# Two half-step mixture-of-experts passes around a gated scan mixer, per batch

A Trainium2 kernel in raw Bass, and a series of changes to it. Each change is traced through the code, then its result is given.

Four batches stay resident in `xt` and go through eight expert passes: passes 0 to 3 are followed by a mixer (convolution, decay scan, gate) for that batch, and passes 4 to 7 end in the store to `out`. With `F` = 512 a pass has `SLOTS` = 8 slots, `NT` is 8 and `PERIOD` is 16; each engine runs its own loop over `step`, and `mixer_at`, `before_pass` and `after_pass` place each stage at an offset within or beyond a period. The tensor engine computes `up` into `hid_ps` and accumulates `down` into `y_ps`, while all other matmuls and transposes share `aux_ps`, where `take_aux` makes each writer wait for the previous result's reader. Every dependence between engines is a semaphore with cumulative counts: SP loads the two chosen experts, the pool scales their second weights, the scalar engine evaluates functions, and the vector engine does statistics, routing and scans.

## The inputs

The reference program's inputs, by name, type and shape:

~~~text
L0_attn_x: float32 [4, 1024, 128]
L0_attn_norm_scale: float32 [128]
L0_attn_conv_w: float32 [128, 1, 4]
L0_attn_conv_b: float32 [128]
L0_attn_in_proj_w: float32 [128, 384]
L0_attn_dt_bias: float32 [128]
L0_attn_head_mix: float32 [16, 16]
L0_attn_out_proj_w: float32 [128, 128]
L0_ffn_gate_w: float32 [128, 8]
L0_ffn_w1: float32 [8, 128, 512]
L0_ffn_b1: float32 [8, 512]
L0_ffn_w2: float32 [8, 512, 128]
L0_ffn_b2: float32 [8, 128]
~~~

## The kernel

This version passes the check below.

~~~python
from contextlib import ExitStack
import concourse.bass as bass
from concourse import mybir
ALU = mybir.AluOpType
ACT = mybir.ActivationFunctionType
F32 = mybir.dt.float32
F32R = mybir.dt.float32r
U32 = mybir.dt.uint32
AX_X = mybir.AxisListType.X
P = 128
HALF = 512
CHUNK = 32
LN_EPS, RMS_EPS = 1e-5, 1e-6
XN_MAX = 60000.0
DT_MIN, DT_MAX = 0.001, 2.0
DECAY_MAX, CUM_DECAY_MAX = 20.0, 80.0
POST = 3
MIX_NORM = 10
MIX_DT, MIX_V, MIX_VS, MIX_GATE = 15, 17, 18, 21
MIX_HEADS = 26
MIX_OUT = 28
PRE_NORM, PRE_ROUTE = 2, 4
def macaron_kernel(nc, x, wpack, gate_w, proj, vecs, rope, out):
    B, N, D = x.shape
    E = gate_w.shape[1]
    F = (wpack.shape[2] - 1) // (2 + 1 / P)
    F = int(round(F))
    FT = F // P
    NT = N // P
    NCH = N // CHUNK
    TOP = 2
    SLOTS = TOP * FT
    PASSES = 2 * B
    PACK = wpack.shape[2]
    B1_AT, W2_AT, B2_AT = F, F + FT, 2 * F + FT
    HBUF = 4
    assert D == P and N == 2 * HALF and PACK == 2 * F + FT + 1
    H = vecs.shape[1] - 4 - 3
    DH = D // H
    with ExitStack() as ctx:
        def sb(name, shape, dt=F32):
            return ctx.enter_context(nc.sbuf_tensor(name, shape, dt))
        def sem(name):
            return ctx.enter_context(nc.semaphore(name))
        hid_ps = ctx.enter_context(nc.psum_tensor("hid_ps", [P, 2, N], F32))
        y_ps = ctx.enter_context(nc.psum_tensor("y_ps", [P, N], F32))
        aux_ps = ctx.enter_context(nc.psum_tensor("aux_ps", [P, N], F32))
        xt = sb("xt", [P, B, NT, D])
        ident = sb("ident", [P, P])
        ones = sb("ones", [P, P])
        neg_half = sb("neg_half", [P, 2, NT])
        gate_sb = sb("gate_sb", [P, E])
        proj_sb = sb("proj_sb", [P, 5, P])
        vec_sb = sb("vec_sb", [P, 7 + H])
        conv_w, conv_b = vec_sb[:, 0:4], vec_sb[:, 4:5]
        dt_bias, norm_scale, mix_col = vec_sb[:, 5:6], vec_sb[:, 6:7], vec_sb[:, 7:7 + H]
        rope_sb = sb("rope_sb", [P, 2, N])
        head_eye = sb("head_eye", [P, DH])
        mix_sb = sb("mix_sb", [P, H, DH])
        in_chunk = sb("in_chunk", [P, N])
        cum_cap = sb("cum_cap", [P, NCH])
        w_sb = sb("w_sb", [P, 2, TOP, PACK])
        f_stat = sb("f_stat", [P, NT, 6])
        f_mv = sb("f_mv", [P, NT, 2])
        f_ve = sb("f_ve", [P, NT])
        f_rstd = sb("f_rstd", [P, NT])
        f_tok = sb("f_tok", [P, NT, D])
        z_hi, z_lo = sb("z_hi", [P, 2, N], F32R), sb("z_lo", [P, 2, N], F32R)
        w1_hi, w1_lo = sb("w1_hi", [P, 2, TOP, F], F32R), sb("w1_lo", [P, 2, TOP, F], F32R)
        zsum = sb("zsum", [P, 1])
        zsum_wide = sb("zsum_wide", [P, P])
        logit = sb("logit", [P, E])
        top_v = sb("top_v", [P, 8])
        top_i = sb("top_i", [P, 8], U32)
        top_d = sb("top_d", [P, 1])
        top_t = sb("top_t", [P, 1])
        coef = sb("coef", [P, 2, TOP])
        bias2a = sb("bias2a", [P, 1])
        bias2 = sb("bias2", [P, 2, 1])
        hid = sb("hid", [P, HBUF, N])
        yt = sb("yt", [P, N])
        m_stat = sb("m_stat", [P, NT, 6])
        m_mv = sb("m_mv", [P, NT, 2])
        m_var = sb("m_var", [P, 2, NT])
        m_inv = sb("m_inv", [P, 2, NT])
        m_h = sb("m_h", [P, NT, D])
        m_tok = sb("m_tok", [P, NT, D])
        PAD = 3
        xs = sb("xs", [P, PAD + N])
        xc = sb("xc", [P, N])
        xc_tanh = sb("xc_tanh", [P, N])
        silu = sb("silu", [P, N])
        dt_e = sb("dt_e", [P, N])
        dt_raw = sb("dt_raw", [P, N])
        dt_t = sb("dt_t", [P, N])
        decay = sb("decay", [P, N])
        dstep = sb("dstep", [P, N])
        alpha = sb("alpha", [P, N])
        small = sb("small", [P, 2, NCH])
        small_e = sb("small_e", [P, 2, NCH])
        cumd = sb("cumd", [P, NCH])
        ncd = sb("ncd", [P, NCH])
        carry = sb("carry", [P, NCH])
        carry_p = sb("carry_p", [P, NCH])
        va = sb("va", [P, N])
        vb = sb("vb", [P, N])
        vr = sb("vr", [P, N])
        u = sb("u", [P, N])
        local = sb("local", [P, N])
        final = sb("final", [P, N])
        gate_t = sb("gate_t", [P, N])
        gated = sb("gated", [P, N])
        def first_of(t):
            return t[:, :].rearrange("p (c t) -> p c t", t=CHUNK)[:, :, 0]
        def last_of(t):
            return t[:, :].rearrange("p (c t) -> p c t", t=CHUNK)[:, :, CHUNK - 1]
        x_in = [sem(f"x_in{b}") for b in range(B)]
        x_in_tail = sem("x_in_tail")
        proj_in, rope_in, small_in, vecs_in = sem("proj_in"), sem("rope_in"), sem("small_in"), sem("vecs_in")
        w1_in = [sem(f"w1_in{i}") for i in range(2)]
        w2_in = [sem(f"w2_in{i}") for i in range(2)]
        out_done = sem("out_done")
        made_ident, made_const, made_proj, made_mix = (
            sem("made_ident"), sem("made_const"), sem("made_proj"), sem("made_mix"))
        f_stats_step, f_aggr_done = sem("f_stats_step"), sem("f_aggr_done")
        f_var_eps, f_rstd_done, f_norm_done = sem("f_var_eps"), sem("f_rstd_done"), sem("f_norm_done")
        f_turned, zt_ready, zsum_ready, zwide_ready = (
            sem("f_turned"), sem("zt_ready"), sem("zsum_ready"), sem("zwide_ready"))
        logits_up, logits_read, top_ready = sem("logits_up"), sem("logits_read"), sem("top_ready")
        index_ready, diff_ready, tanh_ready, coef_ready = (
            sem("index_ready"), sem("diff_ready"), sem("tanh_ready"), sem("coef_ready"))
        zlo_ready, w1_hi_ready, w1_lo_ready = sem("zlo_ready"), sem("w1_hi_ready"), sem("w1_lo_ready")
        bias2a_ready, bias2_ready, w2_scaled = sem("bias2a_ready"), sem("bias2_ready"), sem("w2_scaled")
        hid_up, hid_ready, hid_used = sem("hid_up"), sem("hid_ready"), sem("hid_used")
        yt_ready, y_turned, x_updated = sem("yt_ready"), sem("y_turned"), sem("x_updated")
        m_stats_step, m_aggr_done, m_pool_step = sem("m_stats_step"), sem("m_aggr_done"), sem("m_pool_step")
        m_h_done, m_norm_done, x_plus_h = sem("m_h_done"), sem("m_norm_done"), sem("x_plus_h")
        m_turned, xs_ready, xs_clipped, conv_step = (
            sem("m_turned"), sem("xs_ready"), sem("xs_clipped"), sem("conv_step"))
        silu_tanh, silu_done = sem("silu_tanh"), sem("silu_done")
        dt_up, dt_exp, dt_ln, dt_done = sem("dt_up"), sem("dt_exp"), sem("dt_ln"), sem("dt_done")
        decay_sum, decay_done, dstep_done, first_done = (
            sem("decay_sum"), sem("decay_done"), sem("dstep_done"), sem("first_done"))
        cumd_done, ncd_done, small_done = sem("cumd_done"), sem("ncd_done"), sem("small_done")
        alpha_exp, small_exp, alpha_done = sem("alpha_exp"), sem("small_exp"), sem("alpha_done")
        v_up, v_cos, vs_up, v_sin, v_rot, u_ready = (
            sem("v_up"), sem("v_cos"), sem("vs_up"), sem("v_sin"), sem("v_rot"), sem("u_ready"))
        local_done, carry_done, carry_scaled, u_seeded, final_done = (
            sem("local_done"), sem("carry_done"), sem("carry_scaled"), sem("u_seeded"), sem("final_done"))
        gate_up, gate_tanh, heads_up, gated_done, out_up, x_mixed = (
            sem("gate_up"), sem("gate_tanh"), sem("heads_up"), sem("gated_done"), sem("out_up"), sem("x_mixed"))
        PERIOD = 2 * SLOTS
        LAST = PASSES * PERIOD + POST + 2
        def after_pass(step, offset):
            q, r = divmod(step - offset, PERIOD)
            return [q - 1] if r == 0 and 1 <= q <= PASSES else []
        def mixer_at(step, offset):
            return [b for b in after_pass(step, offset) if b < B]
        def before_pass(step, offset):
            q, r = divmod(step - offset, PERIOD)
            return [q + 1] if r == 0 and 0 <= q < PASSES - 1 else []
        def up_at(step):
            return [step // 2] if step % 2 == 0 and step // 2 < PASSES * SLOTS else []
        def down_at(step):
            return [step // 2 - 1] if step % 2 == 1 and 1 <= step // 2 <= PASSES * SLOTS else []
        block = ctx.enter_context(nc.Block())
        @block.sync
        def _(sp):
            def load_x(b):
                sp.dma_start(xt[:, b, :, :], x[b].rearrange("(t p) d -> p t d", p=P)).then_inc(x_in[b], 16)
            def load_experts(q):
                if q >= 2:
                    sp.wait_ge(hid_used, SLOTS * (q - 1))
                    sp.wait_ge(bias2_ready, q - 1)
                sp.wait_ge(index_ready, q + 1)
                src = []
                for k in range(TOP):
                    e = sp.value_load(top_i[0:1, k:k + 1], min_val=0, max_val=E - 1)
                    src.append(wpack[bass.ds(e, 1), :, :].rearrange("e p n -> p (e n)"))
                    sp.dma_start(w_sb[:, q % 2, k, 0:W2_AT], src[k][:, 0:W2_AT]).then_inc(w1_in[q % 2], 16)
                for k in range(TOP):
                    sp.dma_start(w_sb[:, q % 2, k, W2_AT:], src[k][:, W2_AT:]).then_inc(w2_in[q % 2], 16)
            x0 = x[0].rearrange("(t p) d -> p t d", p=P)
            sp.dma_start(xt[:, 0, 0:NT // 2, :], x0[:, 0:NT // 2, :]).then_inc(x_in[0], 16)
            sp.dma_start(gate_sb[:, :], gate_w).then_inc(small_in, 16)
            load_x(1)
            load_experts(0)
            load_x(2)
            load_x(3)
            for step in range(LAST):
                for q in after_pass(step, POST + 1):
                    if q >= B:
                        sp.wait_ge(x_updated, q + 1)
                        sp.dma_start(out[q - B].rearrange("(t p) d -> p t d", p=P),
                                     xt[:, q - B, :, :]).then_inc(out_done, 16)
                for q in before_pass(step, PRE_ROUTE):
                    load_experts(q)
            sp.wait_ge(out_done, 16 * B)
        @block.gpsimd
        def _(pool):
            pool.dma_start(proj_sb[:, :, :], proj.rearrange("p (k n) -> p k n", n=P)).then_inc(proj_in, 16)
            pool.dma_start(rope_sb[:, :, :], rope.rearrange("k p n -> p k n")).then_inc(rope_in, 16)
            nc.gpsimd.memset(ident[:, :], 0.0).then_inc(made_ident, 1)
            pool.wait_ge(made_ident, 1)
            nc.gpsimd.affine_select(out=ident[:, :], in_=ident[:, :], compare_op=ALU.not_equal, fill=1.0,
                                    base=0, pattern=[[-1, P]], channel_multiplier=1).then_inc(made_ident, 1)
            nc.gpsimd.memset(neg_half[:, :, :], -0.5).then_inc(made_const, 1)
            nc.gpsimd.memset(ones[:, :], 1.0).then_inc(made_const, 1)
            nc.gpsimd.memset(xs[:, 0:PAD], 0.0).then_inc(made_const, 1)
            nc.gpsimd.memset(dstep[:, 0:1], 0.0).then_inc(made_const, 1)
            nc.gpsimd.memset(small[:, 1, 0:1], 0.0).then_inc(made_const, 1)
            nc.gpsimd.memset(cum_cap[:, :], CUM_DECAY_MAX).then_inc(made_const, 1)
            def pass_rstd(q):
                pool.wait_ge(f_aggr_done, NT * (q + 1))
                if q:
                    pool.wait_ge(f_norm_done, NT * q)
                nc.gpsimd.tensor_scalar(f_ve[:, :], f_mv[:, :, 1], LN_EPS, None, ALU.add).then_inc(f_var_eps, 1)
                pool.wait_ge(f_var_eps, q + 1)
                nc.gpsimd.tensor_tensor(f_rstd[:, :], f_ve[:, :], neg_half[:, 0, :], ALU.pow).then_inc(f_rstd_done, 1)
            def scale_w2(q):
                pool.wait_ge(w2_in[q % 2], 16 * TOP * (q // 2 + 1))
                pool.wait_ge(coef_ready, TOP * (q + 1))
                for k in range(TOP):
                    w2 = w_sb[:, q % 2, k, W2_AT:W2_AT + F]
                    nc.gpsimd.tensor_scalar(w2, w2, coef[:, q % 2, k:k + 1], None, ALU.mult).then_inc(w2_scaled, 1)
            def mixer_rms(b):
                pool.wait_ge(m_aggr_done, NT * (b + 1))
                if b:
                    pool.wait_ge(m_h_done, NT * b)
                nc.gpsimd.tensor_scalar(m_var[:, 0, :], m_mv[:, :, 1], LN_EPS, None, ALU.add).then_inc(m_pool_step, 1)
                nc.gpsimd.tensor_scalar(m_var[:, 1, :], m_mv[:, :, 1], 1.0 + RMS_EPS, LN_EPS * RMS_EPS,
                                        ALU.mult, ALU.add).then_inc(m_pool_step, 1)
                pool.wait_ge(m_pool_step, 3 * b + 2)
                nc.gpsimd.tensor_tensor(m_inv[:, :, :], m_var[:, :, :], neg_half[:, :, :],
                                        ALU.pow).then_inc(m_pool_step, 1)
            def mixer_residual(b):
                pool.wait_ge(m_h_done, NT * (b + 1))
                xb = xt[:, b, :, :]
                nc.gpsimd.tensor_tensor(xb, xb, m_h[:, :, :], ALU.add).then_inc(x_plus_h, 1)
            pool.wait_ge(made_const, 2)
            pass_rstd(0)
            nc.gpsimd.memset(in_chunk[:, :], 1.0).then_inc(made_const, 1)
            pool.wait_ge(made_const, 7)
            nc.gpsimd.memset(first_of(in_chunk), 0.0).then_inc(made_const, 1)
            scale_w2(0)
            for step in range(LAST):
                for q in before_pass(step, 0):
                    pass_rstd(q)
                for b in mixer_at(step, POST):
                    mixer_rms(b)
                for b in mixer_at(step, POST + 4):
                    mixer_residual(b)
                for q in before_pass(step, PRE_ROUTE + 3):
                    scale_w2(q)
        @block.scalar
        def _(act):
            def turn_z(q):
                act.wait_ge(f_turned, q + 1)
                if q >= 2:
                    act.wait_ge(hid_up, SLOTS * (q - 1))
                if q:
                    act.wait_ge(zwide_ready, q)
                nc.scalar.activation(z_hi[:, q % 2, :], aux_ps[:, :], ACT.Copy,
                                     accum_out=zsum[:, :]).then_inc(zt_ready, 1)
            def top_tanh(q):
                act.wait_ge(diff_ready, q + 1)
                nc.scalar.activation(top_t[:, :], top_d[:, :], ACT.Tanh, scale=0.5 / N).then_inc(tanh_ready, 1)
            def split_w1(q):
                act.wait_ge(w1_in[q % 2], 16 * TOP * (q // 2 + 1))
                if q >= 2:
                    act.wait_ge(hid_up, SLOTS * (q - 1))
                for k in range(TOP):
                    nc.scalar.activation(w1_hi[:, q % 2, k, :], w_sb[:, q % 2, k, 0:F],
                                         ACT.Copy).then_inc(w1_hi_ready, 1)
            def gelu(slot):
                q, t = divmod(slot, SLOTS)
                act.wait_ge(hid_up, slot + 1)
                if slot >= HBUF:
                    act.wait_ge(hid_used, slot - HBUF + 1)
                k, f = divmod(t, FT)
                bias = w_sb[:, q % 2, k, B1_AT + f:B1_AT + f + 1]
                nc.scalar.activation(hid[:, slot % HBUF, :], hid_ps[:, slot % 2, :], ACT.Gelu,
                                     bias=bias).then_inc(hid_ready, 1)
            def pass_out(q):
                act.wait_ge(hid_used, SLOTS * (q + 1))
                act.wait_ge(bias2_ready, q + 1)
                if q:
                    act.wait_ge(y_turned, q)
                nc.scalar.activation(yt[:, :], y_ps[:, :], ACT.Identity,
                                     bias=bias2[:, q % 2, :]).then_inc(yt_ready, 1)
            def mixer_scale(b):
                act.wait_ge(m_turned, b + 1)
                if b:
                    act.wait_ge(conv_step, 4 * b)
                nc.scalar.activation(xs[:, PAD:], aux_ps[:, :], ACT.Copy, scale=norm_scale).then_inc(xs_ready, 1)
            def mixer_silu(b):
                act.wait_ge(conv_step, 4 * (b + 1))
                if b:
                    act.wait_ge(silu_done, b)
                nc.scalar.activation(xc_tanh[:, :], xc[:, :], ACT.Tanh, scale=0.5).then_inc(silu_tanh, 1)
            def mixer_dt(b):
                act.wait_ge(dt_up, b + 1)
                if b:
                    act.wait_ge(dt_done, b)
                nc.scalar.preload_act_table_set("natural_log_exp_and_others")
                nc.scalar.activation(dt_e[:, :], aux_ps[:, :], ACT.Exp, bias=dt_bias).then_inc(dt_exp, 1)
                act.wait_ge(dt_exp, b + 1)
                nc.scalar.activation(dt_raw[:, :], dt_e[:, :], ACT.Ln, bias=1.0).then_inc(dt_ln, 1)
            def mixer_decay(b):
                act.wait_ge(dstep_done, b + 1)
                if b:
                    act.wait_ge(final_done, b)
                nc.scalar.preload_act_table_set("natural_log_exp_and_others")
                nc.scalar.activation(alpha[:, :], dstep[:, :], ACT.Exp).then_inc(alpha_exp, 1)
                act.wait_ge(small_done, b + 1)
                nc.scalar.activation(small_e[:, :, :], small[:, :, :], ACT.Exp).then_inc(small_exp, 1)
            def mixer_gate(b):
                act.wait_ge(gate_up, b + 1)
                if b:
                    act.wait_ge(gated_done, b)
                nc.scalar.activation(gate_t[:, :], aux_ps[:, :], ACT.Tanh, scale=0.5).then_inc(gate_tanh, 1)
            x0 = x[0].rearrange("(t p) d -> p t d", p=P)
            act.dma_start(xt[:, 0, NT // 2:, :], x0[:, NT // 2:, :]).then_inc(x_in_tail, 16)
            act.dma_start(vec_sb[:, :], vecs).then_inc(vecs_in, 16)
            turn_z(0)
            top_tanh(0)
            split_w1(0)
            act.wait_ge(vecs_in, 16)
            act.wait_ge(made_const, 6)
            for step in range(LAST):
                for b in mixer_at(step, MIX_DT - 1):
                    mixer_silu(b)
                for slot in up_at(step):
                    gelu(slot)
                for q in after_pass(step, 1):
                    pass_out(q)
                for q in before_pass(step, PRE_NORM):
                    turn_z(q)
                for q in before_pass(step, PRE_ROUTE):
                    top_tanh(q)
                for q in before_pass(step, PRE_ROUTE + 3):
                    split_w1(q)
                for b in mixer_at(step, MIX_NORM):
                    mixer_scale(b)
                for b in mixer_at(step, MIX_DT):
                    mixer_dt(b)
                for b in mixer_at(step, MIX_V + 3):
                    mixer_decay(b)
                for b in mixer_at(step, MIX_GATE):
                    mixer_gate(b)
        @block.tensor
        def _(pe):
            def up(slot):
                q, t = divmod(slot, SLOTS)
                k, f = divmod(t, FT)
                if f == 0:
                    pe.wait_ge(w1_hi_ready, TOP * q + k + 1)
                    pe.wait_ge(w1_lo_ready, TOP * q + k + 1)
                if t == 0:
                    pe.wait_ge(zt_ready, q + 1)
                    pe.wait_ge(zlo_ready, q + 1)
                if slot >= 2:
                    pe.wait_ge(hid_ready, slot - 1)
                rows = slice(f * P, (f + 1) * P)
                hi, lo = w1_hi[:, q % 2, k, rows], w1_lo[:, q % 2, k, rows]
                for w, z, first, end in ((hi, z_hi, True, False), (hi, z_lo, False, False), (lo, z_hi, False, True)):
                    for h in range(2):
                        cols = slice(h * HALF, (h + 1) * HALF)
                        last = nc.tensor.matmul(hid_ps[:, slot % 2, cols], w, z[:, q % 2, cols],
                                                start=first, stop=end)
                last.then_inc(hid_up, 1)
            def down(slot):
                q, t = divmod(slot, SLOTS)
                k, f = divmod(t, FT)
                pe.wait_ge(hid_ready, slot + 1)
                if t == 0:
                    pe.wait_ge(w2_scaled, TOP * (q + 1))
                    if q:
                        pe.wait_ge(yt_ready, q)
                w2 = w_sb[:, q % 2, k, W2_AT + f * P:W2_AT + (f + 1) * P]
                for h in range(2):
                    cols = slice(h * HALF, (h + 1) * HALF)
                    last = nc.tensor.matmul(y_ps[:, cols], w2, hid[:, slot % HBUF, cols],
                                            start=t == 0, stop=t == SLOTS - 1)
                last.then_inc(hid_used, 1)
            reader = []
            def take_aux(*next_reader):
                if reader:
                    pe.wait_ge(*reader.pop())
                reader.append(next_reader)
            def turn(tiles):
                for t in range(NT):
                    last = nc.tensor.transpose(aux_ps[:, t * P:(t + 1) * P], tiles(t), ident[:, :])
                return last
            def project(w, src):
                for h in range(2):
                    cols = slice(h * HALF, (h + 1) * HALF)
                    last = nc.tensor.matmul(aux_ps[:, cols], w, src[:, cols], start=True, stop=True)
                return last
            def pre_norm(q):
                pe.wait_ge(f_norm_done, NT * (q + 1))
                take_aux(zlo_ready, q + 1)
                turn(lambda t: f_tok[:, t, :]).then_inc(f_turned, 1)
            def pre_route(q):
                pe.wait_ge(zwide_ready, q + 1)
                take_aux(logits_read, q + 1)
                nc.tensor.matmul(aux_ps[:, 0:E], zsum_wide[:, :], gate_sb[:, :],
                                 start=True, stop=True).then_inc(logits_up, 1)
            def post(q):
                pe.wait_ge(yt_ready, q + 1)
                take_aux(x_updated, q + 1)
                turn(lambda t: yt[:, t * P:(t + 1) * P]).then_inc(y_turned, 1)
            def mixer_norm(b):
                pe.wait_ge(m_norm_done, NT * (b + 1))
                take_aux(xs_ready, b + 1)
                turn(lambda t: m_tok[:, t, :]).then_inc(m_turned, 1)
            def mixer_dt(b):
                pe.wait_ge(silu_done, b + 1)
                if b == 0:
                    pe.wait_ge(made_proj, 1)
                take_aux(dt_exp, b + 1)
                project(proj_sb[:, 0, :], silu).then_inc(dt_up, 1)
            def mixer_v(b):
                take_aux(v_cos, b + 1)
                project(proj_sb[:, 1, :], silu).then_inc(v_up, 1)
            def mixer_vs(b):
                take_aux(v_sin, b + 1)
                project(proj_sb[:, 2, :], silu).then_inc(vs_up, 1)
            def mixer_gate(b):
                take_aux(gate_tanh, b + 1)
                project(proj_sb[:, 3, :], silu).then_inc(gate_up, 1)
            def mixer_heads(b):
                pe.wait_ge(final_done, b + 1)
                if b == 0:
                    pe.wait_ge(made_mix, H)
                take_aux(gated_done, b + 1)
                project(mix_sb[:, :, :].rearrange("p m d -> p (m d)"), final).then_inc(heads_up, 1)
            def mixer_out(b):
                pe.wait_ge(gated_done, b + 1)
                take_aux(x_mixed, b + 1)
                for t in range(NT):
                    cols = slice(t * P, (t + 1) * P)
                    last = nc.tensor.matmul(aux_ps[:, cols], gated[:, cols], proj_sb[:, 4, :],
                                            start=True, stop=True)
                last.then_inc(out_up, 1)
            pe.wait_ge(made_ident, 2)
            pre_norm(0)
            pe.wait_ge(small_in, 16)
            pre_route(0)
            for step in range(LAST):
                for slot in up_at(step):
                    up(slot)
                for slot in down_at(step):
                    down(slot)
                for q in after_pass(step, POST):
                    post(q)
                for q in before_pass(step, PRE_NORM):
                    pre_norm(q)
                for q in before_pass(step, PRE_ROUTE):
                    pre_route(q)
                for b in mixer_at(step, MIX_NORM):
                    mixer_norm(b)
                for b in mixer_at(step, MIX_DT):
                    mixer_dt(b)
                for b in mixer_at(step, MIX_V):
                    mixer_v(b)
                for b in mixer_at(step, MIX_VS):
                    mixer_vs(b)
                for b in mixer_at(step, MIX_GATE):
                    mixer_gate(b)
                for b in mixer_at(step, MIX_HEADS):
                    mixer_heads(b)
                for b in mixer_at(step, MIX_OUT):
                    mixer_out(b)
        @block.vector
        def _(dve):
            V = nc.vector
            def pass_stats(q):
                b = q % B
                if q < B:
                    dve.wait_ge(x_in[b], 16)
                else:
                    dve.wait_ge(x_mixed, b + 1)
                if q:
                    dve.wait_ge(f_rstd_done, q)
                for t in range(NT):
                    if q == 0 and t == NT // 2:
                        dve.wait_ge(x_in_tail, 16)
                    V.bn_stats(f_stat[:, t, :], xt[:, b, t, :]).then_inc(f_stats_step, 1)
                for t in range(NT):
                    dve.wait_ge(f_stats_step, NT * q + t + 1)
                    V.bn_aggr(f_mv[:, t, :], f_stat[:, t, :]).then_inc(f_aggr_done, 1)
            def pass_normalise(q):
                dve.wait_ge(f_rstd_done, q + 1)
                if q:
                    dve.wait_ge(f_turned, q)
                dve.wait_ge(f_aggr_done, NT * (q + 1))
                for t in range(NT):
                    V.tensor_scalar(f_tok[:, t, :], xt[:, q % B, t, :], f_mv[:, t, 0:1], f_rstd[:, t:t + 1],
                                    ALU.subtract, ALU.mult).then_inc(f_norm_done, 1)
            def split_z(q):
                if q >= 2:
                    dve.wait_ge(hid_up, SLOTS * (q - 1))
                V.tensor_tensor(z_lo[:, q % 2, :], aux_ps[:, :], z_hi[:, q % 2, :].bitcast(F32),
                                ALU.subtract).then_inc(zlo_ready, 1)
            def split_w1(q):
                if q >= 2:
                    dve.wait_ge(hid_up, SLOTS * (q - 1))
                for k in range(TOP):
                    dve.wait_ge(w1_hi_ready, TOP * q + k + 1)
                    V.tensor_tensor(w1_lo[:, q % 2, k, :], w_sb[:, q % 2, k, 0:F],
                                    w1_hi[:, q % 2, k, :].bitcast(F32), ALU.subtract).then_inc(w1_lo_ready, 1)
            def widen_sum(q):
                dve.wait_ge(zt_ready, q + 1)
                if q:
                    dve.wait_ge(logits_up, q)
                V.tensor_scalar(zsum_wide[:, :], ones[:, :], zsum[:, 0:1], None, ALU.mult).then_inc(zwide_ready, 1)
                split_z(q)
            def route(q):
                dve.wait_ge(logits_up, q + 1)
                V.tensor_copy(logit[:, :], aux_ps[:, 0:E]).then_inc(logits_read, 1)
                dve.wait_ge(logits_read, q + 1)
                V.max(top_v[:, :], logit[:, :]).then_inc(top_ready, 1)
                dve.wait_ge(top_ready, q + 1)
                if q:
                    dve.wait_ge(w2_in[(q - 1) % 2], 16 * TOP * ((q - 1) // 2 + 1))
                V.max_index(top_i[:, :], top_v[:, :], logit[:, :]).then_inc(index_ready, 1)
                if q:
                    dve.wait_ge(tanh_ready, q)
                V.tensor_tensor(top_d[:, :], top_v[:, 0:1], top_v[:, 1:2], ALU.subtract).then_inc(diff_ready, 1)
            def coefficients(q):
                dve.wait_ge(tanh_ready, q + 1)
                for k in range(TOP):
                    V.tensor_scalar(coef[:, q % 2, k:k + 1], top_t[:, :], 0.25 if k == 0 else -0.25, 0.25,
                                    ALU.mult, ALU.add).then_inc(coef_ready, 1)
            def out_bias(q):
                dve.wait_ge(w2_in[q % 2], 16 * TOP * (q // 2 + 1))
                dve.wait_ge(coef_ready, TOP * (q + 1))
                b2 = [w_sb[:, q % 2, k, B2_AT:B2_AT + 1] for k in range(TOP)]
                V.tensor_scalar(bias2a[:, :], b2[0], coef[:, q % 2, 0:1], None, ALU.mult).then_inc(bias2a_ready, 1)
                dve.wait_ge(bias2a_ready, q + 1)
                V.scalar_tensor_tensor(bias2[:, q % 2, :], b2[1], coef[:, q % 2, 1:2], bias2a[:, :],
                                       ALU.mult, ALU.add).then_inc(bias2_ready, 1)
            def update_x(q):
                dve.wait_ge(y_turned, q + 1)
                xb = xt[:, q % B, :, :].rearrange("p t d -> p (t d)")
                V.tensor_tensor(xb, aux_ps[:, :], xb, ALU.add).then_inc(x_updated, 1)
            def mixer_stats(b):
                dve.wait_ge(x_updated, b + 1)
                for t in range(NT):
                    V.bn_stats(m_stat[:, t, :], xt[:, b, t, :]).then_inc(m_stats_step, 1)
                if b:
                    dve.wait_ge(m_pool_step, 3 * b)
                for t in range(NT):
                    dve.wait_ge(m_stats_step, NT * b + t + 1)
                    V.bn_aggr(m_mv[:, t, :], m_stat[:, t, :]).then_inc(m_aggr_done, 1)
            def mixer_normalise(b):
                dve.wait_ge(m_pool_step, 3 * (b + 1))
                dve.wait_ge(m_aggr_done, NT * (b + 1))
                if b:
                    dve.wait_ge(m_turned, b)
                for t in range(NT):
                    V.tensor_scalar(m_tok[:, t, :], xt[:, b, t, :], m_mv[:, t, 0:1], m_inv[:, 1, t:t + 1],
                                    ALU.subtract, ALU.mult).then_inc(m_norm_done, 1)
                if b:
                    dve.wait_ge(x_plus_h, b)
                for t in range(NT):
                    V.tensor_scalar(m_h[:, t, :], xt[:, b, t, :], m_mv[:, t, 0:1], m_inv[:, 0, t:t + 1],
                                    ALU.subtract, ALU.mult).then_inc(m_h_done, 1)
            def mixer_conv(b):
                dve.wait_ge(xs_ready, b + 1)
                V.tensor_scalar(xs[:, PAD:], xs[:, PAD:], XN_MAX, -XN_MAX, ALU.min, ALU.max).then_inc(xs_clipped, 1)
                dve.wait_ge(xs_clipped, b + 1)
                V.tensor_scalar(xc[:, :], xs[:, 0:N], conv_w[:, 0:1], conv_b, ALU.mult, ALU.add).then_inc(conv_step, 1)
                for k in range(1, 4):
                    dve.wait_ge(conv_step, 4 * b + k)
                    V.scalar_tensor_tensor(xc[:, :], xs[:, k:k + N], conv_w[:, k:k + 1], xc[:, :],
                                           ALU.mult, ALU.add).then_inc(conv_step, 1)
            def mixer_silu(b):
                dve.wait_ge(silu_tanh, b + 1)
                if b:
                    dve.wait_ge(gate_up, b)
                V.scalar_tensor_tensor(silu[:, :], xc_tanh[:, :], 1.0, xc[:, :],
                                       ALU.add, ALU.mult).then_inc(silu_done, 1)
            def mixer_decay(b):
                dve.wait_ge(dt_ln, b + 1)
                V.tensor_scalar(dt_t[:, :], dt_raw[:, :], DT_MIN, DT_MAX, ALU.max, ALU.min).then_inc(dt_done, 1)
                dve.wait_ge(dt_done, b + 1)
                V.tensor_tensor_scan(decay[:, :], in_chunk[:, :], dt_t[:, :], 0.0,
                                     ALU.mult, ALU.add).then_inc(decay_sum, 1)
                dve.wait_ge(decay_sum, b + 1)
                V.tensor_scalar(decay[:, :], decay[:, :], DECAY_MAX, None, ALU.min).then_inc(decay_done, 1)
                dve.wait_ge(decay_done, b + 1)
                if b:
                    dve.wait_ge(alpha_exp, b)
                V.tensor_tensor(dstep[:, 1:N], decay[:, 0:N - 1], decay[:, 1:N], ALU.subtract).then_inc(dstep_done, 1)
                if b:
                    dve.wait_ge(small_exp, b)
                V.tensor_scalar(small[:, 0, :], first_of(decay), -1.0, None, ALU.mult).then_inc(first_done, 1)
                V.tensor_tensor_scan(cumd[:, :], last_of(decay), cum_cap[:, :], 0.0,
                                     ALU.add, ALU.min).then_inc(cumd_done, 1)
                dve.wait_ge(cumd_done, b + 1)
                V.tensor_scalar(ncd[:, :], cumd[:, :], cumd[:, 0:1], DECAY_MAX,
                                ALU.subtract, ALU.min).then_inc(ncd_done, 1)
                dve.wait_ge(ncd_done, b + 1)
                V.tensor_tensor(small[:, 1, 1:NCH], ncd[:, 0:NCH - 1], ncd[:, 1:NCH],
                                ALU.subtract).then_inc(small_done, 1)
                dve.wait_ge(v_sin, b + 1)
                V.tensor_tensor(vr[:, :], va[:, :], vb[:, :], ALU.add).then_inc(v_rot, 1)
                dve.wait_ge(v_rot, b + 1)
                V.tensor_tensor(u[:, :], vr[:, :], dt_t[:, :], ALU.mult).then_inc(u_ready, 1)
            def mixer_cos(b):
                dve.wait_ge(v_up, b + 1)
                V.tensor_tensor(va[:, :], aux_ps[:, :], rope_sb[:, 0, :], ALU.mult).then_inc(v_cos, 1)
            def mixer_sin(b):
                dve.wait_ge(vs_up, b + 1)
                V.tensor_tensor(vb[:, :], aux_ps[:, :], rope_sb[:, 1, :], ALU.mult).then_inc(v_sin, 1)
            def mixer_scan(b):
                dve.wait_ge(alpha_exp, b + 1)
                V.memset(first_of(alpha), 0.0).then_inc(alpha_done, 1)
                dve.wait_ge(alpha_done, b + 1)
                dve.wait_ge(u_ready, b + 1)
                V.tensor_tensor_scan(local[:, :], alpha[:, :], u[:, :], 0.0, ALU.mult, ALU.add).then_inc(local_done, 1)
                dve.wait_ge(local_done, b + 1)
                dve.wait_ge(small_exp, b + 1)
                V.tensor_tensor_scan(carry[:, 1:NCH], last_of(local)[:, 0:NCH - 1], small_e[:, 1, 1:NCH], 0.0,
                                     ALU.add, ALU.mult).then_inc(carry_done, 1)
                dve.wait_ge(carry_done, b + 1)
                V.tensor_tensor(carry_p[:, 1:NCH], carry[:, 1:NCH], small_e[:, 0, 1:NCH],
                                ALU.mult).then_inc(carry_scaled, 1)
                dve.wait_ge(carry_scaled, b + 1)
                V.tensor_tensor(first_of(u)[:, 1:NCH], first_of(u)[:, 1:NCH], carry_p[:, 1:NCH],
                                ALU.add).then_inc(u_seeded, 1)
                dve.wait_ge(u_seeded, b + 1)
                if b:
                    dve.wait_ge(heads_up, b)
                V.tensor_tensor_scan(final[:, :], alpha[:, :], u[:, :], 0.0, ALU.mult, ALU.add).then_inc(final_done, 1)
            def mixer_gated(b):
                dve.wait_ge(gate_tanh, b + 1)
                dve.wait_ge(heads_up, b + 1)
                if b:
                    dve.wait_ge(out_up, b)
                V.scalar_tensor_tensor(gated[:, :], gate_t[:, :], 1.0, aux_ps[:, :],
                                       ALU.add, ALU.mult).then_inc(gated_done, 1)
            def mixer_add(b):
                dve.wait_ge(out_up, b + 1)
                dve.wait_ge(x_plus_h, b + 1)
                xb = xt[:, b, :, :].rearrange("p t d -> p (t d)")
                V.tensor_tensor(xb, aux_ps[:, :], xb, ALU.add).then_inc(x_mixed, 1)
            pass_stats(0)
            pass_normalise(0)
            dve.wait_ge(made_const, 2)
            widen_sum(0)
            route(0)
            coefficients(0)
            split_w1(0)
            dve.wait_ge(proj_in, 16)
            flat = proj_sb[:, :, :].rearrange("p k n -> p (k n)")
            V.tensor_scalar(flat, flat, 0.5, None, ALU.mult).then_inc(made_proj, 1)
            dve.wait_ge(made_ident, 2)
            dve.wait_ge(vecs_in, 16)
            V.tensor_reduce(head_eye[:, :], ident[:, :].rearrange("p (h d) -> p d h", d=DH), AX_X,
                            ALU.add).then_inc(made_proj, 1)
            dve.wait_ge(made_proj, 2)
            for m in range(H):
                V.tensor_scalar(mix_sb[:, m, :], head_eye[:, :], mix_col[:, m:m + 1], None,
                                ALU.mult).then_inc(made_mix, 1)
            out_bias(0)
            dve.wait_ge(made_const, 8)
            dve.wait_ge(rope_in, 16)
            for step in range(LAST):
                for q in before_pass(step, 0):
                    pass_stats(q)
                for q in before_pass(step, 1):
                    pass_normalise(q)
                for q in after_pass(step, POST):
                    update_x(q)
                for b in mixer_at(step, POST):
                    mixer_stats(b)
                for q in before_pass(step, PRE_NORM):
                    widen_sum(q)
                for q in before_pass(step, PRE_ROUTE):
                    route(q)
                    coefficients(q)
                for q in before_pass(step, PRE_ROUTE + 3):
                    split_w1(q)
                    out_bias(q)
                for b in mixer_at(step, POST + 2):
                    mixer_normalise(b)
                for b in mixer_at(step, MIX_NORM):
                    mixer_conv(b)
                for b in mixer_at(step, MIX_DT - 1):
                    mixer_silu(b)
                for b in mixer_at(step, MIX_V):
                    mixer_cos(b)
                for b in mixer_at(step, MIX_VS):
                    mixer_sin(b)
                    mixer_decay(b)
                for b in mixer_at(step, MIX_HEADS - 2):
                    mixer_scan(b)
                for b in mixer_at(step, MIX_HEADS):
                    mixer_gated(b)
                for b in mixer_at(step, MIX_OUT):
                    mixer_add(b)
def kernel(L0_attn_x, L0_attn_norm_scale, L0_attn_conv_w, L0_attn_conv_b, L0_attn_in_proj_w, L0_attn_dt_bias,
           L0_attn_head_mix, L0_attn_out_proj_w, L0_ffn_gate_w, L0_ffn_w1, L0_ffn_b1, L0_ffn_w2, L0_ffn_b2):
    import numpy as np
    import concourse.bacc as bacc
    from concourse.bass_utils import run_bass_kernel_spmd
    def arr(a):
        return np.ascontiguousarray(np.asarray(a))
    x = arr(L0_attn_x)
    B, N, D = x.shape
    H = L0_attn_head_mix.shape[0]
    dh = D // H
    E, _, F = L0_ffn_w1.shape
    ft = F // D
    w2 = arr(L0_ffn_w2).reshape(E, ft, D, D).transpose(0, 2, 1, 3).reshape(E, D, F)
    b1 = arr(L0_ffn_b1).reshape(E, ft, D).transpose(0, 2, 1)
    b2 = arr(L0_ffn_b2)[:, :, None]
    wpack = np.concatenate([arr(L0_ffn_w1), b1, w2, b2], axis=2)
    win = arr(L0_attn_in_proj_w)
    swapped = win[:, D:2 * D].reshape(D, H, 2, dh // 2)[:, :, ::-1, :].reshape(D, D)
    proj = np.concatenate([win[:, :2 * D], swapped, win[:, 2 * D:], arr(L0_attn_out_proj_w)], axis=1)
    vecs = np.concatenate([arr(L0_attn_conv_w).reshape(D, -1), arr(L0_attn_conv_b)[:, None],
                           arr(L0_attn_dt_bias)[:, None], arr(L0_attn_norm_scale)[:, None],
                           np.repeat(arr(L0_attn_head_mix), dh, axis=0)], axis=1)
    inv = (1.0 / np.float32(10000.0) ** (np.arange(0, dh, 2, dtype=np.float32) / np.float32(dh))).astype(np.float32)
    ang = (np.arange(N, dtype=np.float32)[None, :] * inv[:, None]).astype(np.float32).astype(np.float64)
    cos, sin = np.cos(ang), np.sin(ang)
    rope = np.stack([np.tile(np.concatenate([cos, cos]), (H, 1)),
                     np.tile(np.concatenate([-sin, sin]), (H, 1))]).astype(np.float32)
    ins = {"x_dram": x, "wpack_dram": wpack, "gate_w_dram": arr(L0_ffn_gate_w), "proj_dram": proj,
           "vecs_dram": vecs, "rope_dram": rope}
    from concourse import mybir as mb
    nc = bacc.Bacc("TRN2", target_bir_lowering=False, num_devices=1)
    aps = []
    for name in list(ins):
        a = ins[name] = np.ascontiguousarray(ins[name])
        aps.append(nc.dram_tensor(name, a.shape, mb.dt.from_np(a.dtype), kind="ExternalInput").ap())
    res = nc.dram_tensor("out_dram", x.shape, mb.dt.float32, kind="ExternalOutput").ap()
    macaron_kernel(nc, *aps, res)
    r = run_bass_kernel_spmd(nc, [ins], core_ids=[0])
    return r.results[0]["out_dram"]
~~~

## The check

Each version is built for the chip and then run in the instruction-level simulator with its race detector on. The run must end, and the outputs must be finite and agree with the reference within bounds. A version can fail by a data race (a PSUM bank conflict among them), a semaphore race, a deadlock, NaN or inf, wrong values, a read of memory that it has not written, or a refusal by the build. The simulator fills memory that was never written with NaN and refuses most reads of bytes that still belong to an earlier tile.

## Change 1, to the kernel above

~~~diff
--- before.py
+++ after.py
@@ -15,11 +15,11 @@
 DT_MIN, DT_MAX = 0.001, 2.0
 DECAY_MAX, CUM_DECAY_MAX = 20.0, 80.0
 POST = 3
-MIX_NORM = 10
-MIX_DT, MIX_V, MIX_VS, MIX_GATE = 15, 17, 18, 21
-MIX_HEADS = 26
-MIX_OUT = 28
-PRE_NORM, PRE_ROUTE = 2, 4
+MIX_NORM = 9
+MIX_DT, MIX_V, MIX_VS, MIX_GATE = 15, 17, 18, 20
+MIX_HEADS = 24
+MIX_OUT = 27
+PRE_NORM, PRE_ROUTE = 5, 7
 def macaron_kernel(nc, x, wpack, gate_w, proj, vecs, rope, out):
     B, N, D = x.shape
     E = gate_w.shape[1]
@@ -237,6 +237,15 @@
                 pool.wait_ge(m_h_done, NT * (b + 1))
                 xb = xt[:, b, :, :]
                 nc.gpsimd.tensor_tensor(xb, xb, m_h[:, :, :], ALU.add).then_inc(x_plus_h, 1)
+            def mixer_input(b):
+                pool.wait_ge(v_cos, b + 1)
+                pool.wait_ge(v_sin, b + 1)
+                if b:
+                    pool.wait_ge(final_done, b)
+                nc.gpsimd.tensor_tensor(vr[:, :], va[:, :], vb[:, :], ALU.add).then_inc(v_rot, 1)
+                pool.wait_ge(v_rot, b + 1)
+                pool.wait_ge(dt_done, b + 1)
+                nc.gpsimd.tensor_tensor(u[:, :], vr[:, :], dt_t[:, :], ALU.mult).then_inc(u_ready, 1)
             pool.wait_ge(made_const, 2)
             pass_rstd(0)
             nc.gpsimd.memset(in_chunk[:, :], 1.0).then_inc(made_const, 1)
~~~

The change assigns new step offsets to the mixer stages and to `PRE_NORM` and `PRE_ROUTE`, and defines `mixer_input` on the pool engine. Two things are to be checked: whether every `aux_ps` reader named in `take_aux` can finish before the next writer under the new step order, and whether `v_rot` and `u_ready` are incremented exactly once per batch.

Counted within a 16-step period, the tensor engine now writes `aux_ps` in the order `mixer_v` 1, `mixer_vs` 2, `post` 3, `mixer_gate` 4, `pre_norm` 5, `pre_route` 7, `mixer_heads` 8, `mixer_norm` 9, `mixer_out` 11, `mixer_dt` 15. Each reader is called at its writer's own step. What a reader needs besides comes from earlier steps or from scalar work of the same step: the scalar `mixer_gate` at 4 follows `mixer_decay` at `MIX_V + 3`, also 4, fed by vector work of step 2; `mixer_gated` at 8 needs `mixer_scan` of 6; `mixer_add` at 11 needs `x_plus_h` from pool step 7. `pass_stats(4)` at step 48 needs `x_mixed` 1, raised at step 43. Each reader can thus finish before the next writer, and `take_aux` enforces it.

The pool's step loop calls `pass_rstd`, `mixer_rms`, `mixer_residual` and `scale_w2`, so `mixer_input` is defined without being run. `v_rot` and `u_ready` rise in the vector engine's `mixer_decay`, one line each, and `mixer_at` calls it once per batch. Both counts reach `b + 1` after batch `b`.

Verdict: it passes the check.

Result: the version passed the check.

## Change 2, on top of change 1

~~~diff
--- before.py
+++ after.py
@@ -253,14 +253,16 @@
             nc.gpsimd.memset(first_of(in_chunk), 0.0).then_inc(made_const, 1)
             scale_w2(0)
             for step in range(LAST):
-                for q in before_pass(step, 0):
+                for q in before_pass(step, PRE_NORM - 3):
                     pass_rstd(q)
                 for b in mixer_at(step, POST):
                     mixer_rms(b)
-                for b in mixer_at(step, POST + 4):
+                for b in mixer_at(step, POST + 3):
                     mixer_residual(b)
-                for q in before_pass(step, PRE_ROUTE + 3):
+                for q in before_pass(step, PRE_ROUTE + 4):
                     scale_w2(q)
+                for b in mixer_at(step, MIX_VS):
+                    mixer_input(b)
         @block.scalar
         def _(act):
             def turn_z(q):
@@ -347,7 +349,7 @@
                     turn_z(q)
                 for q in before_pass(step, PRE_ROUTE):
                     top_tanh(q)
-                for q in before_pass(step, PRE_ROUTE + 3):
+                for q in before_pass(step, PRE_ROUTE + 4):
                     split_w1(q)
                 for b in mixer_at(step, MIX_NORM):
                     mixer_scale(b)
@@ -614,12 +616,10 @@
                 dve.wait_ge(ncd_done, b + 1)
                 V.tensor_tensor(small[:, 1, 1:NCH], ncd[:, 0:NCH - 1], ncd[:, 1:NCH],
                                 ALU.subtract).then_inc(small_done, 1)
-                dve.wait_ge(v_sin, b + 1)
-                V.tensor_tensor(vr[:, :], va[:, :], vb[:, :], ALU.add).then_inc(v_rot, 1)
-                dve.wait_ge(v_rot, b + 1)
-                V.tensor_tensor(u[:, :], vr[:, :], dt_t[:, :], ALU.mult).then_inc(u_ready, 1)
             def mixer_cos(b):
                 dve.wait_ge(v_up, b + 1)
+                if b:
+                    dve.wait_ge(v_rot, b)
                 V.tensor_tensor(va[:, :], aux_ps[:, :], rope_sb[:, 0, :], ALU.mult).then_inc(v_cos, 1)
             def mixer_sin(b):
                 dve.wait_ge(vs_up, b + 1)
@@ -678,33 +678,34 @@
             dve.wait_ge(made_const, 8)
             dve.wait_ge(rope_in, 16)
             for step in range(LAST):
-                for q in before_pass(step, 0):
+                for q in before_pass(step, PRE_NORM - 3):
                     pass_stats(q)
-                for q in before_pass(step, 1):
+                for q in before_pass(step, PRE_NORM - 2):
                     pass_normalise(q)
                 for q in after_pass(step, POST):
                     update_x(q)
                 for b in mixer_at(step, POST):
                     mixer_stats(b)
+                for b in mixer_at(step, POST + 1):
+                    mixer_normalise(b)
                 for q in before_pass(step, PRE_NORM):
                     widen_sum(q)
                 for q in before_pass(step, PRE_ROUTE):
                     route(q)
                     coefficients(q)
-                for q in before_pass(step, PRE_ROUTE + 3):
+                for q in before_pass(step, PRE_ROUTE + 4):
                     split_w1(q)
                     out_bias(q)
-                for b in mixer_at(step, POST + 2):
-                    mixer_normalise(b)
                 for b in mixer_at(step, MIX_NORM):
                     mixer_conv(b)
                 for b in mixer_at(step, MIX_DT - 1):
                     mixer_silu(b)
+                for b in mixer_at(step, MIX_DT + 1):
+                    mixer_decay(b)
                 for b in mixer_at(step, MIX_V):
                     mixer_cos(b)
                 for b in mixer_at(step, MIX_VS):
                     mixer_sin(b)
-                    mixer_decay(b)
                 for b in mixer_at(step, MIX_HEADS - 2):
                     mixer_scan(b)
                 for b in mixer_at(step, MIX_HEADS):
~~~

The change calls `mixer_input` on the pool engine in place of the vector engine's `vr` and `u` instructions, runs `mixer_decay` earlier, and shifts several other calls. Two things are to be checked: whether `dt_t` is rewritten only after the pool's read of it for the previous batch, and whether `va` and `vb` are rewritten only after the pool has added them.

The pool reads `dt_t` in the instruction that raises `u_ready`. `mixer_scan(b)` on the vector engine waits for `u_ready` at `b + 1` and is called at `MIX_HEADS - 2` = 22. `mixer_decay(b + 1)` is called at offset 16 of the next batch, which is 32 counted from batch `b`, ten steps later on the same engine. The engine that rewrites `dt_t` has already seen the read complete.

`mixer_cos(b)` writes `va` behind `dve.wait_ge(v_rot, b)`, so the pool's addition for batch `b - 1` is over. `mixer_sin(b)` writes `vb` a step later on that engine, behind the same wait. In the other direction `mixer_input` waits for `v_cos` and `v_sin` at `b + 1`, and for `final_done` at `b` before it overwrites `vr` and `u`.

These waits end as well. `mixer_input(b)` at offset 18 needs `dt_done` from offset 16, `v_cos` from 17, `v_sin` from 18 and the previous batch's scan; `pass_rstd` ahead of it needs `pass_stats`, which the vector engine runs first in that step.

Verdict: it passes the check.

Result: the version passed the check.

## Change 3, on top of change 2

~~~diff
--- before.py
+++ after.py
@@ -362,7 +362,7 @@
         @block.tensor
         def _(pe):
             def up(slot):
-                q, t = divmod(slot, SLOTS)
+                q, t = divmod(step, SLOTS)
                 k, f = divmod(t, FT)
                 if f == 0:
                     pe.wait_ge(w1_hi_ready, TOP * q + k + 1)
@@ -381,7 +381,7 @@
                                                 start=first, stop=end)
                 last.then_inc(hid_up, 1)
             def down(slot):
-                q, t = divmod(slot, SLOTS)
+                q, t = divmod(step, SLOTS)
                 k, f = divmod(t, FT)
                 pe.wait_ge(hid_ready, slot + 1)
                 if t == 0:
@@ -595,6 +595,8 @@
                                        ALU.add, ALU.mult).then_inc(silu_done, 1)
             def mixer_decay(b):
                 dve.wait_ge(dt_ln, b + 1)
+                if b:
+                    dve.wait_ge(u_ready, b)
                 V.tensor_scalar(dt_t[:, :], dt_raw[:, :], DT_MIN, DT_MAX, ALU.max, ALU.min).then_inc(dt_done, 1)
                 dve.wait_ge(dt_done, b + 1)
                 V.tensor_tensor_scan(decay[:, :], in_chunk[:, :], dt_t[:, :], 0.0,
~~~

The change derives `q` and `t` in the tensor engine's `up` and `down` from `step` rather than `slot`, and adds a `u_ready` wait to `mixer_decay`. Two things are to be checked: whether `dt_t` is rewritten only after the previous batch's read of it, and whether `q`, `k` and `f` select the weights, waits and start flags belonging to each slot.

`mixer_decay(b)` now waits for `u_ready` at `b` directly before it writes `dt_t`, and the pool raises `u_ready` with the instruction that reads `dt_t`. The first place holds.

`down_at` returns slots on odd steps only, and `divmod(step, SLOTS)` with `SLOTS` = 8 leaves an odd `t` there. `if t == 0` in `down` never opens, which removes the wait on `w2_scaled`. The first call, slot 0 at step 3, has `q` = 0, `t` = 3, `k` = 0, `f` = 3 and reads 128 columns from `W2_AT + 384`, filled by the DMA that raises `w2_in[0]`. It waits for `hid_ready` 1 alone. Behind that stand `gelu(0)`, `up(0)` and both `split_w1(0)`, tied to `w1_in[0]`, the DMA of `0:W2_AT`. The read is unordered against the load, and against `scale_w2(0)`: a data race.

One more fault shows as values: `up(1)` at step 2 takes `f` = 2 instead of 1. A third would park the engines: `up(4)` at step 8 has `q` = 1 and waits for `w1_hi_ready` 3, which the scalar engine raises at step 11, behind the `gelu(4)` that needs `up(4)`. Values are compared after the run and the unordered read stands at step 3, so the race is met first.

Verdict: it fails with a data race.

Result: the version failed with a data race.

~~~text
RaceCondition: Single-core race (core 0)
READ(w_sb) without proper synchronization with prior op WRITE(w_sb) that updates w2_in0 to 16, but this READ only waited on w2_in0 >= 0. The prior op is SDMA packets on HWDGE queue of SP (qSPDynamicHW) engines 0,1,2,3,4,5,6,7,8,9,10,11,12,13,14,15 (#5 on engine 0).
Prior Instruction I-88 :  SP DMACopy out=[dt.float32@w_sb_set+516:[[4116, 128], [1, 513]], R64[SP_bcreg0_lo:SP_bcreg0_hi]] in=[dt.float32@wpack_dram_set:R[SP_tmp_86][[1029, 128], [1, 513]], R64[SP_bcreg0_lo:SP_bcreg0_hi]] queue=qSPDynamicHW mode=Copy oob_is_err=True cce_op=AluOpType.bypass single_packet=False ant_dge_precooked=True  update:S[w2_in0]+=16
[cut]
~~~

## Change 4, to the kernel above

~~~diff
--- before.py
+++ after.py
@@ -338,7 +338,7 @@
                     turn_z(q)
                 for q in before_pass(step, PRE_ROUTE):
                     top_tanh(q)
-                for q in before_pass(step, PRE_ROUTE + 3):
+                for q in before_pass(step, PRE_ROUTE + 4):
                     split_w1(q)
                 for b in mixer_at(step, MIX_NORM):
                     mixer_scale(b)
@@ -584,6 +584,8 @@
                                        ALU.add, ALU.mult).then_inc(silu_done, 1)
             def mixer_decay(b):
                 dve.wait_ge(dt_ln, b + 1)
+                if b:
+                    dve.wait_ge(u_ready, b)
                 V.tensor_scalar(dt_t[:, :], dt_raw[:, :], DT_MIN, DT_MAX, ALU.max, ALU.min).then_inc(dt_done, 1)
                 dve.wait_ge(dt_done, b + 1)
                 V.tensor_tensor_scan(decay[:, :], in_chunk[:, :], dt_t[:, :], 0.0,
~~~

The change runs the scalar engine's `split_w1` one step later, at `PRE_ROUTE + 4`, and adds a `u_ready` wait for later batches to `mixer_decay`. Two things are to be checked: whether the scalar engine can reach its `split_w1` while the vector engine's `split_w1` waits on `w1_hi_ready`, and whether `u_ready` can reach `b` before `mixer_decay` needs it.

For pass 1 the vector engine's `split_w1(1)` stands at step 7 and waits for `w1_hi_ready` 3 and 4; the scalar engine's stands at step 8, behind `gelu(4)`. `gelu(4)` needs `hid_up` 5 and `hid_used` 1. `up(4)` at step 8 needs `hid_ready` 3 from `gelu(2)` of step 4, and `w1_hi_ready` and `w1_lo_ready` at 2, given before the loop; `down(0)` ran at step 3. The scalar `split_w1(1)` then needs `w1_in[1]`, which SP loads once `route(1)` of step 4 has raised `index_ready`. In later periods the tensor engine's uses of `aux_ps` before step 8 end with `mixer_gate` at local step 5, served by earlier vector work. The scalar engine gets through while the vector engine waits.

`u_ready` is raised by the last instruction of `mixer_decay` on the vector engine itself. `mixer_decay(b - 1)` runs 16 steps ahead of `mixer_decay(b)`, and `mixer_scan(b - 1)` between them already waits for `u_ready` at `b`. The count is there when the added wait is reached.

Verdict: it passes the check.

Result: the version passed the check.

## Change 5, on top of change 4

~~~diff
--- before.py
+++ after.py
@@ -584,8 +584,6 @@
                                        ALU.add, ALU.mult).then_inc(silu_done, 1)
             def mixer_decay(b):
                 dve.wait_ge(dt_ln, b + 1)
-                if b:
-                    dve.wait_ge(u_ready, b)
                 V.tensor_scalar(dt_t[:, :], dt_raw[:, :], DT_MIN, DT_MAX, ALU.max, ALU.min).then_inc(dt_done, 1)
                 dve.wait_ge(dt_done, b + 1)
                 V.tensor_tensor_scan(decay[:, :], in_chunk[:, :], dt_t[:, :], 0.0,
~~~

The change removes from `mixer_decay` the wait that held batches after the first until `u_ready` reached `b`. Two things are to be checked: whether the previous batch's read of `dt_t` into `u` is finished before `dt_t` is rewritten, and whether every remaining consumer of `u`, starting with `mixer_scan`, is still ordered behind the write of `u`.

`dt_t` is read by the `tensor_tensor` that writes `u`, the last line of `mixer_decay`, and its completion raises `u_ready`. For batch 0 that call is at step 16 + 18 = 34. `mixer_scan(0)` at step 16 + 24 = 40 holds `dve.wait_ge(u_ready, b + 1)`, a wait for 1. `mixer_decay(1)` rewrites `dt_t` at step 50. All three are on the vector engine, so by step 50 it has passed a wait that proves the read over; each later batch repeats this 16 steps on.

`u` is consumed in `mixer_scan` by the `local` scan, by the add into `first_of(u)` and by the `final` scan. The first stands behind the `u_ready` wait, the add behind `local_done`, `carry_done` and `carry_scaled`, and the last behind `u_seeded`, so each follows the write it needs.

The next write of `u`, in `mixer_decay(1)`, also comes after those reads: `mixer_gated(0)` at step 42 waits for `heads_up` 1, which the tensor engine raises after `final_done` 1. The removed wait repeated an order that remains.

Verdict: it passes the check.

Result: the version passed the check.
